# A change to a kernel

A Trainium2 kernel in raw Bass. Each change is traced through the code before it is run; then its result is given, and at the end why.

## The inputs

The reference program's inputs, by name, type and shape:

~~~text
L0_attn_a_x_in: float32 [8, 512, 128]
L0_attn_a_W_in: float32 [128, 256]
L0_attn_a_W_x: float32 [128, 160]
L0_attn_a_W_dt: float32 [128, 128]
L0_attn_a_b_dt: float32 [128]
L0_attn_a_A_log: float32 [128, 16]
L0_attn_a_D_param: float32 [128]
L0_attn_a_W_out: float32 [128, 128]
L0_attn_a_ln_g: float32 [128]
L0_attn_a_ln_b: float32 [128]
L0_attn_b_Wq: float32 [128, 128]
L0_attn_b_Wk: float32 [128, 128]
L0_attn_b_Wv: float32 [128, 128]
L0_attn_b_Wo: float32 [128, 128]
L0_attn_b_bo: float32 [128]
L0_ffn_w_gate: float32 [352, 128]
L0_ffn_w_up: float32 [352, 128]
L0_ffn_w_down: float32 [128, 352]
L1_attn_a_Wq: float32 [128, 1024]
L1_attn_a_Wk: float32 [128, 1024]
L1_attn_a_Wv: float32 [128, 1024]
L1_attn_a_Wo: float32 [1024, 128]
L1_attn_a_Wf: float32 [128, 16]
L1_attn_a_bf: float32 [16]
L1_attn_a_Wg: float32 [128, 1024]
L1_attn_a_qnw: float32 [1024]
L1_attn_a_knw: float32 [1024]
L1_attn_a_onw: float32 [64]
L1_attn_a_kconv_w: float32 [1024, 4]
L1_attn_a_vconv_w: float32 [1024, 4]
L1_attn_b_qkv_w: float32 [384, 128]
L1_attn_b_qkv_b: float32 [384]
L1_attn_b_out_w: float32 [128, 128]
L1_attn_b_out_b: float32 [128]
L1_ffn_weight: float32 [128, 128]
~~~

## The kernel

This version passes the check below. Parts that the changes do not touch are left out, as marked.

~~~python
from collections import namedtuple
from contextlib import ExitStack
import concourse.bass as bass
from concourse import mybir
F32 = mybir.dt.float32
BF16 = mybir.dt.bfloat16
I32 = mybir.dt.int32
ALU = mybir.AluOpType
ACT = mybir.ActivationFunctionType
AX_X = mybir.AxisListType.X
P = 128
D = 128
B = 8
T = 512
NT = T // P
N_STATE = 16
FF = 352
FQ = 16
FB = FF // FQ
KF = 3
HEADS_A = 16
DH_A = 64
GA = HEADS_A // 2
TAPS = 4
WIN = 2
# ... lines 26 to 30 left out
LATE = 2
# ... lines 32 to 59 left out
    def sb(self, name, shape, dt=F32):
        return self.stack.enter_context(self.nc.sbuf_tensor(f"{self.name}_{name}", shape, dt))
    def ps(self, name, shape, dt=F32):
        return self.stack.enter_context(self.nc.psum_tensor(f"{self.name}_ps_{name}", shape, dt))
    def sems(self, names):
        found = {n: self.nc.alloc_semaphore(f"{self.name}_{n}") for n in names.split()}
        self.used += found.values()
        return named(**found)
# ... lines 68 to 78 left out
def pipeline_pairs(engine, step, number=B):
# ... lines 80 to 187 left out
        scale = st.sb("scale", [P, nblk])
# ... lines 189 to 278 left out
def ssm_stages(nc, w, X, XN):
    with Stage(nc, "ssm") as outer:
# ... lines 281 to 401 left out
        with Stage(nc, "scan") as st:
            PAIRS = N_STATE // 2
# ... lines 404 to 520 left out
        with Stage(nc, "ln_ssm") as st:
# ... lines 522 to 527 left out
            with st.block() as block:
# ... lines 529 to 551 left out
                def _(dve):
# ... lines 553 to 559 left out
                    def scale(n):
# ... lines 561 to 572 left out
def ffn0_stages(nc, w, X):
    XB = P // FQ
    PAIRS = B // 2
    def widen(t, n):
        return t.rearrange("p (n o) -> p n o", o=1).broadcast_to([P, t.shape[1], n])
    with Stage(nc, "ffn") as outer:
        XQ = outer.sb("xq", [P, B, T])
        with Stage(nc, "fx") as st:
            TOK = 2 * NT
            NB = TOK * XB
            RING = 3
# ... lines 584 to 586 left out
            ssq, var, lnv, rough, v1, v2, rstd = (st.sb(n, [P, PAIRS, TOK]) for n in ("ssq", "var", "lnv", "rough", "v1", "v2", "rstd"))
# ... lines 588 to 590 left out
            with st.block() as block:
                @block.tensor
                def _(pe):
                    def center(g):
                        k, before = g % PAIRS, g - RING
# ... lines 596 to 600 left out
                        for t in range(TOK):
                            n, at = 2 * k + t // NT, t % NT * P
# ... lines 603 to 707 left out
        with Stage(nc, "fh") as st:
# ... lines 709 to 720 left out
            def real(j):
                return 0 <= j < G
            with st.block() as block:
                @block.tensor
                def _(pe):
# ... lines 726 to 733 left out
                    def turn(j):
                        pe.wait_ge(s.hq, j + 1)
                        pe.wait_ge(s.ht, 2 * j)
                        for c in range(KF):
                            cols = min(P, FF - c * P)
# ... lines 739 to 762 left out
                def _(act):
                    def gated(j):
# ... lines 765 to 921 left out
def norm_ffn1_stage(nc, w, X, out=None):
    HALF = B // 2
    with Stage(nc, "sf") as st:
# ... lines 925 to 932 left out
        with st.block() as block:
# ... lines 934 to 994 left out
            def _(dve):
# ... lines 996 to 1002 left out
                def scale(n):
# ... lines 1004 to 1029 left out
def forgetting_attention_stages(nc, w, X, XN):
    ncum_rows = nc.dram_tensor("ncum_rows", (P, KF, T), BF16, kind="Internal").ap()
    with Stage(nc, "fa") as outer:
        loaded, stored = outer.sems("loaded stored")
        held = named(
            wp=outer.sb("wp", [P, GA, 4, P]), wo=outer.sb("wo", [P, GA, P]), vec=outer.sb("vec", [P, GA, 3 + 2 * TAPS]), nc=outer.sb("nc", [P, KF, T], BF16), cr=[outer.sb(f"cr{k}", [P, T], BF16) for k in range(3)], mhl=outer.sb("mhl", [P, NT, 2, DH_A], BF16),
# ... lines 1036 to 1039 left out
def forget_gates(nc, w, XN, ncum_rows, held):
    with Stage(nc, "fg") as st:
        fps = st.ps("f", [P, T])
        ab, e, ln, mn, ng, cum, r1, r2, ones = (st.sb(n, [P, T]) for n in ("ab", "e", "ln", "mn", "ng", "cum", "r1", "r2", "ones"))
        NC, CR, MHL = held.nc, held.cr, held.mhl
        s = st.sems("ones zero made f ab e ln mn ng cum hi r1 mid r2 lo put")
        with st.block() as block:
# ... lines 1047 to 1072 left out
            def _(dve):
# ... lines 1074 to 1081 left out
                dve.memset(MHL[:, :, :, 0:3], 1.0).then_inc(s.made, 1)
# ... lines 1083 to 1087 left out
                dve.tensor_tensor(ng[:, :], ln[:, :], mn[:, :], ALU.subtract).then_inc(s.ng, 1)
                dve.wait_ge(s.ng, 1)
                dve.tensor_tensor_scan(cum[:, :], ones[:, :], ng[:, :], 0.0, ALU.mult, ALU.add).then_inc(s.cum, 1)
                dve.wait_ge(s.cum, 1)
                dve.tensor_copy(NC[:, 0, :], cum[:, :]).then_inc(s.hi, 1)
                dve.wait_ge(s.hi, 1)
                dve.tensor_tensor(r1[:, :], cum[:, :], NC[:, 0, :], ALU.subtract).then_inc(s.r1, 1)
                dve.wait_ge(s.r1, 1)
                dve.tensor_copy(NC[:, 1, :], r1[:, :]).then_inc(s.mid, 1)
                dve.wait_ge(s.mid, 1)
                dve.tensor_tensor(r2[:, :], r1[:, :], NC[:, 1, :], ALU.subtract).then_inc(s.r2, 1)
                dve.wait_ge(s.r2, 1)
                dve.tensor_copy(NC[:, 2, :], r2[:, :]).then_inc(s.lo, 1)
def forget_units(nc, w, X, XN, ncum_rows, held):
# ... lines 1102 to 1108 stand in the diff
    CUT = T // FOLD
    rows_dram = nc.dram_tensor("rms_rows", (U // WIN + 4, 96, CUT), F32, kind="Internal").ap()
    roots_dram = rows_dram.rearrange("j (r s) c -> j r (s c)", s=FOLD)
    def real(u):
        return 0 <= u < U
    def seen(u, each=1):
        return each * min(max(u, 0), U)
    def windows(i):
        q, o = i // WIN + 3, i // WIN - 1
        return (q if 0 <= q < U // WIN else None), (o if 0 <= o < U // WIN else None)
    def folded(j):
        return 32 * (min(j, U // WIN) + max(j - 4, 0))
    def rows_of(q, o):
        return slice(0 if q is not None else 64, 96 if o is not None else 64)
    with Stage(nc, "fu") as st:
        wp, wo, vec = held.wp, held.wo, held.vec
        qw, ow = st.sb("qw", [P, GA]), st.sb("ow", [P, GA])
        KV = st.sb("kv", [P, 2, T])
        VS = [st.sb(f"vs{k}", [P, T]) for k in range(2)]
        K = [st.sb(f"ks{k}", [P, T]) for k in range(KR)]
# ... lines 1129 to 1141 stand in the diff
        SG = st.sb("sg", [P, T])
        OG = [st.sb(f"og{k}", [P, T]) for k in range(2)]
        MS = st.sb("ms", [96, T])
        VAR, ROOT, STEP1, STEP2 = (st.sb(n, [96, CUT]) for n in ("var", "root", "step1", "step2"))
# ... lines 1146 to 1164 stand in the diff
                sp.wait_ge(held.loaded, 16 * (GA + 2))
                sp.wait_ge(held.stored, 16)
                for i in range(-AHEAD, U + OUT + 2):
                    u = i + 2
                    if real(u):
                        n, g = divmod(u, GA)
                        sp.wait_ge(s.sc, seen(u - 2, 3))
                        for h in range(2):
                            row = HEADS_A * n + 2 * g + h
                            sp.dma_start(CR[u % 3][64 * h:64 * h + KF, :], ncum_rows[row, :, :]).then_inc(crs[u % 3], 16)
                        sp.wait_ge(s.put, 16 * (u // WIN + 1))
                        sp.wait_ge(s.qn, u)
                        sp.wait_ge(s.kn, u)
                        for j in range(2):
                            for h in range(2):
                                row = ROWS * j + 2 * (u % WIN) + h
                                sp.dma_start(RB[head(h), j, :], roots_dram[u // WIN, row:row + 1, :].broadcast_to([64, T])).then_inc(s.rb, 16)
                    if i % WIN == 1 and windows(i - 3) != (None, None):
                        j, r = (i - 3) // WIN + 3, rows_of(*windows(i - 3))
                        sp.wait_ge(s.r, j + 1)
                        sp.wait_ge(s.put, 16 * j)
                        sp.dma_start(rows_dram[j, r, :], R[j % 2][r, :]).then_inc(s.put, 16)
# ... lines 1187 to 1193 left out
                    if i % WIN == 1 and windows(i - 1) != (None, None):
# ... lines 1195 to 1198 left out
                        for g in range(3):
                            if g < 2 and r.start == 0:
                                sp.dma_start(VAR[32 * g:32 * g + 32, :], MS[32 * g:32 * g + ROWS, :]).then_inc(s.fold, 16)
                            elif g == 2 and r.stop == 96:
                                for h in range(2):
                                    sp.dma_start(VAR[64 + 16 * h:80 + 16 * h, :], MS[64 + ROWS * h:64 + ROWS * h + WIN, :]).then_inc(s.fold, 16)
                for k in range(3):
                    sp.wait_ge(crs[k], 32 * len(range(k, U, 3)))
                sp.wait_ge(s.rb, 64 * U)
                sp.wait_ge(s.ro, 32 * U)
            @block.tensor
            def _(pe):
                def scores(b, blocks):
                    k, q, cr = KN[b % 3], QN[b % 3], CR[b % 3]
                    for t, at in blocks:
                        for h in range(2):
                            pe.matmul(sps[:, h, at:at + T - t * P], k[head(h), t * P:(t + 1) * P], q[head(h), t * P:T], start=(at == 0), stop=False)
                    pe.wait_ge(s.rr, b + 1)
                    for t, at in blocks:
                        for h in range(2):
                            pe.matmul(sps[:, h, at:at + T - t * P], cr[head(h), t * P:(t + 1) * P], RR[head(h), t * P:T], start=False, stop=False)
                    for t, at in blocks:
                        for j in range(2):
                            for h in range(2):
                                m = pe.matmul(sps[:, h, at:at + P], w.eye2[head(h), j, :], w.past2[head(h), j, :], start=False, stop=(j == 1 and t == blocks[-1][0]))
                    m.then_inc(s.sc, 1)
                def maximum(u, blocks):
# ... lines 1226 to 1232 stand in the diff
                    for t, at in blocks:
                        for j in range(2):
# ... lines 1235 to 1372 stand in the diff
                        act.wait_ge(s.fold, folded(q))
                        act.activation(MS[0:64, :], ssps[0:64, :], ACT.Identity, bias=w.eps_rms[0:64, 0:1]).then_inc(s.msq, 1)
                    if o is not None:
                        act.wait_ge(s.so, WIN * o + WIN)
                        act.wait_ge(s.fold, folded(o + 4))
                        for k, cols in THIRDS:
# ... lines 1379 to 1431 stand in the diff
                        dve.wait_ge(s.sc, seen(u - 2, 3))
# ... lines 1433 to 1498 stand in the diff
                pool.tensor_tensor(qw[:, :], vec[:, :, 0], vec[:, :, 1], ALU.mult).then_inc(s.set, 1)
                pool.wait_ge(s.set, 1)
                pool.tensor_scalar(qw[:, :], qw[:, :], 0.5 * DH_A ** -0.5, None, ALU.mult).then_inc(s.set, 1)
# ... lines 1502 to 1532 stand in the diff
                        pool.wait_ge(s.ya, j + 1)
                        pool.tensor_tensor(e, y, y, ALU.mult).then_inc(s.yb, 1)
                        pool.wait_ge(s.yb, j + 1)
                        pool.tensor_tensor(e, e, x, ALU.mult).then_inc(s.yc, 1)
                        pool.wait_ge(s.yc, j + 1)
# ... lines 1538 to 1547 stand in the diff
                        pool.tensor_tensor(e, e, x, ALU.mult).then_inc(s.yf, 1)
                        pool.wait_ge(s.yf, j + 1)
                        pool.tensor_scalar(f, e, 0.375, -1.25, ALU.mult, ALU.add).then_inc(s.yg, 1)
                        pool.wait_ge(s.yg, j + 1)
                        pool.tensor_tensor(f, f, e, ALU.mult).then_inc(s.yh, 1)
                        pool.wait_ge(s.yh, j + 1)
                        pool.tensor_scalar(f, f, 1.875, None, ALU.add).then_inc(s.yi, 1)
# ... lines 1555 to 1564 stand in the diff
        V = outer.sb("v", [P, B, T])
        stack = [outer.sb(f"stack{n}", [64 + ROPE_ROWS, HEADS_B // 2, T], BF16) for n in "qk"]
        parts = [outer.sb(n, [P, 2, B, T], BF16) for n in ("hi", "mid", "lo")]
        un = [outer.sb(f"un{k}", [P, 2, T]) for k in range(2)]
        first = outer.sems("first").first
        rope_project(nc, w, XN, V, parts_dram, stack, first, parts, un)
        rope_attend(nc, w, X, V, parts_dram, stack, first, parts, un)
def load_stack(sp, stack, parts_dram, n, pairs, sem):
    for r, (kp, qp) in enumerate(ROPE_ORDER):
        for j, part in ((0, qp), (1, kp)):
            src = parts_dram[part, j, :, n, :].rearrange("(p e d) t -> e d p t", e=2, d=DH_B)
# ... lines 1576 to 1578 left out
def rope_project(nc, w, XN, V, parts_dram, stack, first, parts, un):
    with Stage(nc, "rp") as st:
# ... lines 1581 to 1584 left out
        rb, rot, d1 = ([st.sb(f"{n}{k}", [P, 2, T]) for k in range(2)] for n in ("rb", "rot", "d1"))
        sq, cl, ln = (st.sb(n, [P, 2, T]) for n in ("sq", "cl", "ln"))
        s = st.sems("main comp v vc ra rb rot sq ss cl ln r un hi d1 mid lo put put0")
        def real(n):
            return 0 <= n < B
        with st.block() as block:
            @block.sync
            def _(sp):
                def put(n, sem):
# ... lines 1594 to 1688 left out
def rope_attend(nc, w, X, V, parts_dram, stack, first, parts, un):
    ROWS = ROPE_ROWS
    PAIRS = HEADS_B // 2
    GROUPS = HEADS_B // 4
    STEPS = GROUPS * NT
    U = 2 * STEPS
    LOAD = 16 * 4 * len(ROPE_ORDER)
    with Stage(nc, "rt") as st:
# ... lines 1697 to 1702 left out
        RING = 3
        sps = [st.ps(f"s{k}", [P, 2, T]) for k in range(RING)]
# ... lines 1705 to 1708 left out
        rest = [st.sb(f"rest{k}", [P, 2, T]) for k in range(LATE)]
# ... lines 1710 to 1714 left out
        with st.block() as block:
# ... lines 1716 to 1755 left out
            def _(pe):
                def scores(n, k, i):
                    q4, t = divmod(k, NT)
                    u = U * n + 2 * k + i
                    pe.wait_ge(s.exp, max(u - RING + 1, 0))
                    for e in range(2):
                        rows = slice(64 * e, 64 * e + ROWS)
                        m = pe.matmul(sps[u % RING][:, e, :], stack[1][rows, 2 * q4 + i, t * P:(t + 1) * P], stack[0][rows, 2 * q4 + i, :], start=True, stop=True)
                    m.then_inc(s.sc, 1)
                def values(n, k):
                    q4, t = divmod(k, NT)
                    pe.wait_ge(s.exp, U * n + 2 * k + 2)
                    if t == 0:
                        pe.wait_ge(s.osb, GROUPS * n + q4)
                        pe.wait_ge(s.va, NT * n + NT)
                    for j in range(4):
                        m = pe.matmul(ops[32 * j:32 * j + 32, :], va[:, t, 4 * q4 + j, :], pr[k % 2][j // 2][:, j % 2, :], start=(t == 0), stop=(t == NT - 1))
                    m.then_inc(s.pv, 1)
# ... lines 1774 to 1859 left out
def hybrid_kernel(nc, d, out, stop=99):
    Stage.opened.clear()
    with Stage(nc, "w") as st:
        X = st.sb("X", [P, B, T])
        XN = st.sb("XN", [P, B, T])
# ... lines 1865 to 1879 left out
        sems = st.sems("early loaded passed")
# ... lines 1881 to 1896 left out
        lo, hi = stop if isinstance(stop, tuple) else (0, stop)
# ... lines 1898 to 1901 left out
def constants():
# ... lines 1903 to 1908 left out
    head, low = np.arange(P) // DH_A, np.arange(P) % DH_A
# ... lines 1910 to 1940 left out
def layouts(x, i):
# ... lines 1942 to 1959 left out
    cols = [i["L1_attn_a_qnw"].reshape(GA, P, 1), i["L1_attn_a_knw"].reshape(GA, P, 1), np.broadcast_to(onw[None, :, None], (GA, P, 1)),
# ... lines 1961 to 1983 left out
~~~

## The check

Each version is built for the chip and then run in the instruction-level simulator with its race detector on. The run must end, and the outputs must be finite and agree with the reference within bounds. A version can fail by a data race, a semaphore race, a deadlock, NaN or inf, wrong values, a read of memory that it has not written, or a refusal by the build. The simulator fills memory that was never written with NaN and refuses most reads of bytes that still belong to an earlier tile.

## Change 1, to the kernel above

~~~diff
--- before.py
+++ after.py
@@ -1102,7 +1102,8 @@
     U = B * GA
     AHEAD = 4 * WIN
     OUT = WIN + 2
-    KR, VR, NR = 7, 8, 6
+    NEAR = 2
+    KR, VR, NR = 7, 3, 6
     THIRDS = ((0, slice(0, 171)), (1, slice(171, 342)), (3, slice(342, T)))
     ROWS = 2 * WIN
     FOLD = 32 // ROWS
@@ -1129,13 +1130,16 @@
         Q = [st.sb(f"qs{k}", [P, T]) for k in range(KR)]
         VT = [st.sb(f"vt{k}", [P, NT, P]) for k in range(VR)]
         NUM = [st.sb(f"num{k}", [P, T]) for k in range(NR)]
-        Q2, K2, N2 = (st.sb(n, [P, T]) for n in ("sqq", "sqk", "sqn"))
+        Q2 = [st.sb(f"sqq{k}", [P, T]) for k in range(2)]
+        K2, N2 = st.sb("sqk", [P, T]), st.sb("sqn", [P, T])
         P0 = [st.sb(f"p0{k}", [P, 2, T]) for k in range(2)]
         P13, P2 = st.sb("p13", [P, 2, T]), st.sb("p2", [P, 2, T // 2])
+        DS = st.sb("ds", [P, 2, T - P])
         RB, RO = st.sb("rb", [P, 2, T]), st.sb("ro", [P, T])
         QN = [st.sb(f"qn{k}", [P, T]) for k in range(3)]
         KN = [st.sb(f"kn{k}", [P, T]) for k in range(3)]
-        QM, KM = st.sb("qm", [P, T], BF16), st.sb("km", [P, T], BF16)
+        QM = [st.sb(f"qm{k}", [P, T], BF16) for k in range(2)]
+        KM = [st.sb(f"km{k}", [P, T], BF16) for k in range(2)]
         CR, MHL = held.cr, held.mhl
         RR = st.sb("rr", [P, T], BF16)
         nm = st.sb("nm", [P, NT, 2])
@@ -1146,19 +1150,17 @@
         R = [st.sb(f"r{k}", [96, CUT]) for k in range(2)]
         kvps, sps, mps = (st.ps(n, [P, 2, T]) for n in ("kv", "s", "m"))
         nps, ssps = st.ps("n", [P, T]), st.ps("ss", [P, T])
-        s = st.sems("set kvp tap t1 t2 cv th sk sv vt vc qp qc q2 k2 sa so dsq msq mso fold bits ya yb yc yd y1 ye yf yg yh yi r rb ro put cr0 cr1 cr2 qn kn qm km "
-                    "mx red hi ml rt rr sc ex pv d1 d2 ds n2 nc gp tg sg gated og wo x")
+        s = st.sems("set kp vp tapk tapv k1 k2 k3 v1 v2 v3 thk thv sk sv vt vc qp qc q2 kk sa so dsq msq mso fold bits ya yb yc yd y1 ye yf yg yh yi r rb ro put "
+                    "cr0 cr1 cr2 qn kn qm km mx red hi ml rt rr sc ex pv d1 d2 ds n2 nc gp tg sg gated og wo x")
         crs = (s.cr0, s.cr1, s.cr2)
         def head(h):
             return slice(64 * h, 64 * h + 64)
-        def second(a):
-            return a % 2 == 1 and a < AHEAD - 2
-        def projected(a, j):
-            return ((nps[:, :], sps[:, 1, :])[j]) if second(a) else kvps[:, j, :]
-        def taken(a):
-            return P13 if second(a) else KV
-        def emptied(a):
-            return max(a - 1, 0) if a < AHEAD - 1 else a
+        def place(a):
+            return 1 if a % 2 == 1 and a < AHEAD - NEAR else 0
+        def vacated(a):
+            return max(a - 1, 0) if a <= AHEAD - NEAR else a
+        def cleared(e):
+            return AHEAD - NEAR if e == 0 else 0
         with st.block() as block:
             @block.sync
             def _(sp):
@@ -1226,7 +1228,7 @@
                     cr = CR[u % 3]
                     for t, at in blocks:
                         for h in range(2):
-                            pe.matmul(mps[:, h, at:at + (t + 1) * P], QM[head(h), t * P:(t + 1) * P], KM[head(h), 0:(t + 1) * P], start=(at == 0), stop=False)
+                            pe.matmul(mps[:, h, at:at + (t + 1) * P], QM[u % 2][head(h), t * P:(t + 1) * P], KM[u % 2][head(h), 0:(t + 1) * P], start=(at == 0), stop=False)
                     for t, at in blocks:
                         for h in range(2):
                             pe.matmul(mps[:, h, at:at + (t + 1) * P], w.pick[head(h), :], cr[head(h), 0:(t + 1) * P], start=False, stop=False)
@@ -1235,138 +1237,155 @@
                             for h in range(2):
                                 m = pe.matmul(mps[:, h, at + t * P:at + (t + 1) * P], w.eye2[head(h), j, :], w.mask2[head(h), j, :], start=False, stop=(j == 1 and t == blocks[-1][0]))
                     m.then_inc(s.mx, 1)
-                def values(b, blocks):
-                    for t, p in blocks:
+                def values(p):
+                    for t, e in ((0, P0[p % 2]), (1, P13[:, :, 0:3 * P]), (3, P13[:, :, 3 * P:T]), (2, P2)):
                         for h in range(2):
-                            m = pe.matmul(nps[head(h), t * P:T], VT[b % VR][:, t, head(h)], p[:, h, :], start=(t == 0), stop=(t == 2))
+                            m = pe.matmul(nps[head(h), t * P:T], VT[p % VR][:, t, head(h)], e[:, h, :], start=(t == 0), stop=(t == 2))
                     m.then_inc(s.pv, 1)
+                def denominators(p, k, alone):
+                    first, rest = P0[p % 2], DS
+                    pe.matmul(ssps[96:P, 0:P], w.seld[:, 0, k, :], first[:, 0, 0:P], start=(k == 0), stop=False)
+                    pe.matmul(ssps[96:P, P:T], w.seld[:, 0, k, :], rest[:, 0, :], start=False, stop=False)
+                    pe.matmul(ssps[0:32, 0:P], w.seld[:, 1, k, :], first[:, 1, 0:P], start=(k == 0 and alone), stop=False)
+                    for q, cols in THIRDS:
+                        at = slice(max(cols.start, P), cols.stop)
+                        v = pe.matmul(ssps[32 * q:32 * q + 32, at], w.seld[:, 1, k, :], rest[:, 1, at.start - P:at.stop - P], start=(k == 0 and alone and q == 1), stop=(k == WIN - 1))
+                    v.then_inc(s.so, 1)
                 pe.wait_ge(held.loaded, 16 * (GA + 2))
-                for i in range(-AHEAD, U + OUT + 2):
-                    a, d, m, b, p, c, o = i + AHEAD, i + AHEAD - 1, i + 1, i, i - 1, i - OUT, i - OUT - 1
+                for i in range(-AHEAD, U + OUT + 3):
+                    a, d, e, f, m, b, p, c, o = i + AHEAD, i + AHEAD - 1, i + NEAR, i + NEAR - 1, i + 1, i, i - 1, i - OUT, i - OUT - 2
+                    if real(a):
+                        n, g = divmod(a, GA)
+                        pe.wait_ge(s.sk, vacated(a))
+                        pe.matmul(kvps[:, place(a), :], wp[:, g, 1, :], XN[:, n, :], start=True, stop=True).then_inc(s.kp, 1)
+                    if real(o) and o % 2:
+                        g = o % GA
+                        pe.wait_ge(s.red, seen(b + 1, 4))
+                        pe.wait_ge(s.og, o + 1)
+                        pe.matmul(mps[:, 0, :], wo[:, g - 1, :], OG[0][:, :], start=True, stop=False)
+                        pe.matmul(mps[:, 0, :], wo[:, g, :], OG[1][:, :], start=False, stop=True).then_inc(s.wo, 1)
+                    if real(a) or real(c):
+                        pe.wait_ge(s.ex, seen(b, 3))
+                    if real(c):
+                        n, g = divmod(c, GA)
+                        pe.wait_ge(s.sg, c)
+                        pe.matmul(sps[:, 1, :], wp[:, g, 3, :], XN[:, n, :], start=True, stop=True).then_inc(s.gp, 1)
+                    if real(a):
+                        n, g = divmod(a, GA)
+                        pe.wait_ge(s.q2, a)
+                        pe.matmul(sps[:, 0, :], wp[:, g, 0, :], XN[:, n, :], start=True, stop=True).then_inc(s.qp, 1)
+                    if real(b):
+                        pe.wait_ge(s.ml, b + 1)
+                        for t in range(NT):
+                            k = pe.transpose(mps[:, 1, :].bitcast(BF16)[:, t * P:(t + 1) * P], MHL[:, t, :, :].rearrange("p h c -> p (h c)"), w.identb[:, :])
+                        k.then_inc(s.rt, 1)
+                    if real(e):
+                        n, g = divmod(e, GA)
+                        pe.wait_ge(s.sk, cleared(e))
+                        pe.wait_ge(s.sv, e)
+                        pe.matmul(kvps[:, 1, :], wp[:, g, 2, :], XN[:, n, :], start=True, stop=True).then_inc(s.vp, 1)
+                    if real(f):
+                        pe.wait_ge(s.sv, f + 1)
+                        pe.wait_ge(s.vc, f)
+                        pe.wait_ge(s.nc, seen(p))
+                        for t in range(NT):
+                            k = pe.transpose(nps[:, t * P:(t + 1) * P], VS[f % 2][:, t * P:(t + 1) * P], w.ident[:, :])
+                        k.then_inc(s.vt, 1)
                     if real(b):
                         pe.wait_ge(s.qn, b + 1)
                         pe.wait_ge(s.kn, b + 1)
                         pe.wait_ge(crs[b % 3], 32 * (b // 3 + 1))
-                        pe.wait_ge(s.q2, seen(a))
-                        pe.wait_ge(s.sg, seen(c))
+                        pe.wait_ge(s.q2, seen(a + 1))
+                        pe.wait_ge(s.sg, seen(c + 1))
                         scores(b, ((0, 0),))
                     if real(m):
                         pe.wait_ge(s.qm, m + 1)
                         pe.wait_ge(s.km, m + 1)
                         pe.wait_ge(crs[m % 3], 32 * (m // 3 + 1))
-                        pe.wait_ge(s.rr, m)
-                        pe.wait_ge(s.vc, seen(d))
-                        pe.wait_ge(s.x, seen(o) // 2)
+                        pe.wait_ge(s.rr, seen(b + 1))
+                        pe.wait_ge(s.x, seen(o + 1) // 2)
                         maximum(m, ((3, 0),))
-                    if real(a):
-                        n, g = divmod(a, GA)
-                        pe.wait_ge(s.sk, emptied(a))
-                        pe.wait_ge(s.sv, emptied(a))
-                        for j in range(2):
-                            pe.matmul(projected(a, j), wp[:, g, 1 + j, :], XN[:, n, :], start=True, stop=True).then_inc(s.kvp, 1)
+                    if real(p):
+                        pe.wait_ge(s.vc, seen(f + 1))
+                        pe.wait_ge(s.ex, 3 * p + 3)
+                        pe.wait_ge(s.nc, p)
+                        values(p)
                     if real(b):
                         pe.wait_ge(s.ex, 3 * b + 1)
                         scores(b, ((1, 0), (3, 3 * P)))
                     if real(m):
                         pe.wait_ge(s.red, 4 * m + 1)
                         maximum(m, ((0, 0), (2, P)))
-                    if real(b):
-                        pe.wait_ge(s.vc, b + 1)
-                        pe.wait_ge(s.nc, b)
-                        values(b, ((0, P0[b % 2]),))
-                        pe.wait_ge(s.ex, 3 * b + 2)
-                        scores(b, ((2, 0),))
-                    if real(m):
-                        pe.wait_ge(s.red, 4 * m + 3)
-                        maximum(m, ((1, 0),))
                     k = d % WIN
                     if real(d):
                         pe.wait_ge(s.q2, d + 1)
-                        pe.wait_ge(s.k2, d + 1)
+                        pe.wait_ge(s.kk, d + 1)
                         pe.wait_ge(s.msq, d // WIN)
                     if real(p):
                         pe.wait_ge(s.n2, p + 1)
                         pe.wait_ge(s.ds, p + 1)
                         pe.wait_ge(s.mso, p // WIN)
                     if real(d):
-                        pe.matmul(ssps[0:32, :], w.selq[:, k, :], Q2[:, :], start=(k == 0), stop=(k == WIN - 1 and not real(p)))
+                        pe.matmul(ssps[0:32, :], w.selq[:, k, :], Q2[d % 2][:, :], start=(k == 0), stop=(k == WIN - 1 and not real(p)))
                         pe.matmul(ssps[32:64, :], w.selk[:, k, :], K2[:, :], start=(k == 0), stop=(k == WIN - 1 and not real(p))).then_inc(s.sa, 1)
                     if real(p):
                         pe.matmul(ssps[64:96, :], w.selo[:, k, :], N2[:, :], start=(k == 0), stop=(k == WIN - 1))
-                        pe.matmul(ssps[96:P, :], w.seld[:, 0, k, :], P0[p % 2][:, 0, :], start=(k == 0), stop=False)
-                        for q, cols in THIRDS:
-                            v = pe.matmul(ssps[32 * q:32 * q + 32, cols], w.seld[:, 1, k, :], P0[p % 2][:, 1, cols], start=(k == 0 and q < 2 and not real(d)), stop=(k == WIN - 1))
-                        v.then_inc(s.so, 1)
-                    if real(a) or real(c):
-                        pe.wait_ge(s.ex, seen(b + 1, 3))
-                    if real(a):
-                        n, g = divmod(a, GA)
-                        pe.wait_ge(s.q2, a)
-                        pe.matmul(sps[:, 0, :], wp[:, g, 0, :], XN[:, n, :], start=True, stop=True).then_inc(s.qp, 1)
-                    if real(c):
-                        n, g = divmod(c, GA)
-                        pe.wait_ge(s.sg, c)
-                        pe.matmul(sps[:, 1, :], wp[:, g, 3, :], XN[:, n, :], start=True, stop=True).then_inc(s.gp, 1)
-                    if real(d):
-                        pe.wait_ge(s.red, seen(m + 1, 4))
-                        pe.wait_ge(s.vc, d)
-                        pe.wait_ge(s.sv, d + 1)
-                        for t in range(NT):
-                            k = pe.transpose(mps[:, 1, t * P:(t + 1) * P], VS[d % 2][:, t * P:(t + 1) * P], w.ident[:, :])
-                        k.then_inc(s.vt, 1)
-                    if real(o) and o % 2:
-                        g = o % GA
-                        pe.wait_ge(s.red, seen(m + 1, 4))
-                        pe.wait_ge(s.x, o // 2)
-                        pe.wait_ge(s.og, o + 1)
-                        pe.matmul(mps[:, 0, :], wo[:, g - 1, :], OG[0][:, :], start=True, stop=False)
-                        pe.matmul(mps[:, 0, :], wo[:, g, :], OG[1][:, :], start=False, stop=True).then_inc(s.wo, 1)
+                        denominators(p, k, not real(d))
                     if real(b):
                         pe.wait_ge(s.ex, 3 * b + 2)
-                        values(b, ((1, P13[:, :, 0:3 * P]), (3, P13[:, :, 3 * P:T])))
-                        pe.wait_ge(s.ex, 3 * b + 3)
-                        values(b, ((2, P2),))
+                        scores(b, ((2, 0),))
                     if real(m):
-                        pe.wait_ge(s.vc, seen(d + 1))
-                        pe.wait_ge(s.ml, m + 1)
-                        for t in range(NT):
-                            k = pe.transpose(mps[:, 1, :].bitcast(BF16)[:, t * P:(t + 1) * P], MHL[:, t, :, :].rearrange("p h c -> p (h c)"), w.identb[:, :])
-                        k.then_inc(s.rt, 1)
+                        pe.wait_ge(s.red, 4 * m + 3)
+                        maximum(m, ((1, 0),))
             @block.scalar
             def _(act):
                 act.wait_ge(held.loaded, 16 * (GA + 2))
                 for i in range(-AHEAD, U + OUT + 1):
-                    a, d, m, b, p, c, u = i + AHEAD, i + AHEAD - 1, i + 1, i, i - 1, i - OUT, i + 2
+                    a, e, f, b, p, c, u = i + AHEAD, i + NEAR, i + NEAR - 1, i, i - 1, i - OUT, i + 2
                     q, o = windows(i - 1) if i % WIN == 1 else (None, None)
-                    def tanhs():
-                        if real(a):
-                            act.wait_ge(s.cv, 2 * a + 2)
-                            if second(a):
-                                act.activation(projected(a, 0), taken(a)[:, 0, :], ACT.Tanh, scale=0.5)
-                                act.activation(projected(a, 1), taken(a)[:, 1, :], ACT.Tanh, scale=0.5).then_inc(s.th, 1)
-                            else:
-                                act.activation(kvps[:, :, :], KV[:, :, :], ACT.Tanh, scale=0.5).then_inc(s.th, 1)
-                    def queries():
-                        if real(a):
-                            act.wait_ge(s.qp, a + 1)
-                            act.wait_ge(s.qn, seen(a - KR + 1))
-                            act.activation(Q[a % KR][:, :], sps[:, 0, :], ACT.Copy).then_inc(s.qc, 1)
-                            act.wait_ge(s.sa, a)
-                            act.activation(Q2[:, :], sps[:, 0, :], ACT.Square).then_inc(s.q2, 1)
-                    def gates():
-                        if real(c):
-                            act.wait_ge(s.gp, c + 1)
-                            act.wait_ge(s.gated, c)
-                            act.activation(SG[:, :], sps[:, 1, :], ACT.Tanh, scale=0.5).then_inc(s.tg, 1)
+                    def tap(a, j, at, ready, done):
+                        act.wait_ge(ready, a + 1)
+                        last = 3 + TAPS * j + TAPS - 1
+                        act.activation(KV[:, at, :], kvps[:, at, :], ACT.Copy, scale=vec[:, a % GA, last:last + 1]).then_inc(done, 1)
+                    def tanh(a, at, ready, done):
+                        act.wait_ge(ready, a + 1)
+                        act.activation(kvps[:, at, :], KV[:, at, :], ACT.Tanh, scale=0.5).then_inc(done, 1)
                     if real(p):
-                        act.wait_ge(s.pv, 3 * p + 3)
-                        act.wait_ge(s.so, p)
-                        act.activation(N2[:, :], nps[:, :], ACT.Square).then_inc(s.n2, 1)
-                        act.wait_ge(s.og, seen(p - NR + 1))
-                        act.activation(NUM[p % NR][:, :], nps[:, :], ACT.Copy).then_inc(s.nc, 1)
+                        act.wait_ge(s.sc, 3 * p + 3)
+                        act.wait_ge(s.pv, p)
+                        act.wait_ge(s.ds, p)
+                        act.activation(P2[:, :, :], sps[:, :, 0:T // 2], ACT.Exp).then_inc(s.ex, 1)
+                    if real(a):
+                        act.wait_ge(s.sk, vacated(a))
+                        tap(a, 0, place(a), s.kp, s.tapk)
+                    if real(c):
+                        act.wait_ge(s.gp, c + 1)
+                        act.wait_ge(s.gated, c)
+                        act.activation(SG[:, :], sps[:, 1, :], ACT.Tanh, scale=0.5).then_inc(s.tg, 1)
+                    if real(a):
+                        act.wait_ge(s.qp, a + 1)
+                        act.wait_ge(s.qn, seen(a - KR + 1))
+                        act.activation(Q[a % KR][:, :], sps[:, 0, :], ACT.Copy).then_inc(s.qc, 1)
+                        act.wait_ge(s.sa, max(a - 1, 0))
+                        act.activation(Q2[a % 2][:, :], sps[:, 0, :], ACT.Square).then_inc(s.q2, 1)
+                    if real(b):
+                        act.wait_ge(s.rt, b + 1)
+                        act.wait_ge(s.sc, 3 * b)
+                        act.activation(RR[:, :], mps[:, 1, :].bitcast(BF16)[:, 0:T], ACT.Copy).then_inc(s.rr, 1)
+                    if real(e):
+                        act.wait_ge(s.sk, cleared(e))
+                        act.wait_ge(s.sv, e)
+                        tap(e, 1, 1, s.vp, s.tapv)
+                    if real(f):
+                        act.wait_ge(s.vt, f + 1)
+                        act.wait_ge(s.pv, seen(f - VR + 1))
+                        act.activation(VT[f % VR][:, :, :].rearrange("p t c -> p (t c)"), nps[:, :], ACT.Copy).then_inc(s.vc, 1)
+                    if real(a):
+                        tanh(a, place(a), s.k3, s.thk)
                     if real(b):
                         act.wait_ge(s.sc, 3 * b + 1)
                         act.wait_ge(s.so, seen(b - 1))
+                        act.wait_ge(s.pv, seen(b - 1))
                         act.activation(P0[b % 2][:, :, :], sps[:, :, :], ACT.Exp).then_inc(s.ex, 1)
                     if q is not None:
                         act.wait_ge(s.sa, WIN * q + WIN)
@@ -1379,53 +1398,74 @@
                             act.activation(MS[64:96, cols], ssps[32 * k:32 * k + 32, cols], ACT.Square, scale=RMS_EPS ** 0.5).then_inc(s.dsq, 1)
                         act.wait_ge(s.dsq, 4 * o + 3)
                         act.activation(MS[64:64 + WIN, 0:342], ssps[96:96 + WIN, 0:342], ACT.Square, scale=RMS_EPS ** 0.5).then_inc(s.dsq, 1)
-                    if real(a):
-                        act.wait_ge(s.sk, emptied(a))
-                        act.wait_ge(s.sv, emptied(a))
-                        for j in range(2):
-                            act.wait_ge(s.kvp, 2 * a + j + 1)
-                            tap = 3 + TAPS * j + TAPS - 1
-                            act.activation(taken(a)[:, j, :], projected(a, j), ACT.Copy, scale=vec[:, a % GA, tap:tap + 1]).then_inc(s.tap, 1)
+                    if real(p):
+                        act.wait_ge(s.pv, p + 1)
+                        act.wait_ge(s.so, p)
+                        act.activation(N2[:, :], nps[:, :], ACT.Square).then_inc(s.n2, 1)
+                        act.wait_ge(s.og, seen(p - NR + 1))
+                        act.activation(NUM[p % NR][:, :], nps[:, :], ACT.Copy).then_inc(s.nc, 1)
+                    if real(e):
+                        tanh(e, 1, s.v3, s.thv)
                     if real(b):
                         act.wait_ge(s.sc, 3 * b + 2)
+                        act.wait_ge(s.pv, b)
                         act.wait_ge(s.ds, b)
                         act.activation(P13[:, :, :], sps[:, :, :], ACT.Exp).then_inc(s.ex, 1)
-                        act.wait_ge(s.sc, 3 * b + 3)
-                        act.activation(P2[:, :, :], sps[:, :, 0:T // 2], ACT.Exp).then_inc(s.ex, 1)
                     if real(u):
-                        act.wait_ge(s.mx, seen(u, 3))
+                        act.wait_ge(s.mx, seen(u - 1, 3))
                         act.wait_ge(s.qn, u + 1)
-                        act.activation(QM[:, :], QN[u % 3][:, :], ACT.Copy).then_inc(s.qm, 1)
+                        act.activation(QM[u % 2][:, :], QN[u % 3][:, :], ACT.Copy).then_inc(s.qm, 1)
                         act.wait_ge(s.kn, u + 1)
-                        act.activation(KM[:, :], KN[u % 3][:, :], ACT.Copy).then_inc(s.km, 1)
-                    def transposed():
-                        if real(d):
-                            act.wait_ge(s.vt, d + 1)
-                            act.wait_ge(s.pv, seen(d - VR + 1, 3))
-                            act.activation(VT[d % VR][:, :, :].rearrange("p t c -> p (t c)"), mps[:, 1, :], ACT.Copy).then_inc(s.vc, 1)
-                    if not real(m):
-                        queries()
-                        transposed()
-                        tanhs()
-                        gates()
-                    else:
-                        tanhs()
-                        queries()
-                        gates()
-                        transposed()
-                    if real(m):
-                        act.wait_ge(s.rt, m + 1)
-                        act.wait_ge(s.sc, 3 * m)
-                        act.activation(RR[:, :], mps[:, 1, :].bitcast(BF16)[:, 0:T], ACT.Copy).then_inc(s.rr, 1)
+                        act.activation(KM[u % 2][:, :], KN[u % 3][:, :], ACT.Copy).then_inc(s.km, 1)
             @block.vector
             def _(dve):
                 dve.wait_ge(held.loaded, 16 * (GA + 2))
-                for i in range(-AHEAD, U + OUT + 2):
-                    a, m, c, o, u = i + AHEAD, i + 1, i - OUT, i - OUT - 1, i + 2
+                for i in range(-AHEAD, U + OUT + 3):
+                    a, e, m, b, c, o, u = i + AHEAD, i + NEAR, i + 1, i, i - OUT, i - OUT - 1, i + 2
+                    q, v = windows(i - 1) if i % WIN == 1 else (None, None)
+                    def tap(a, j, k, at, before, done):
+                        dve.wait_ge(before, a + 1)
+                        w = 3 + TAPS * k + TAPS - 1 - j
+                        acc = KV[:, at, j:T]
+                        dve.scalar_tensor_tensor(acc, kvps[:, at, 0:T - j], vec[:, a % GA, w:w + 1], acc, ALU.mult, ALU.add).then_inc(done, 1)
+                    if real(b):
+                        dve.wait_ge(s.mx, 3 * b + 3)
+                        dve.tensor_reduce(nm[:, 1, :], mps[:, :, 0:2 * P], AX_X, ALU.max, negate=True).then_inc(s.red, 1)
+                        dve.wait_ge(s.red, 4 * b + 4)
+                        dve.wait_ge(s.rt, b)
+                        dve.tensor_copy(MHL[:, :, :, 3], nm[:, :, :]).then_inc(s.hi, 1)
+                        dve.wait_ge(s.hi, b + 1)
+                        dve.tensor_tensor(MHL[:, :, :, 4], nm[:, :, :], MHL[:, :, :, 3], ALU.subtract).then_inc(s.ml, 1)
+                    if real(a):
+                        tap(a, 1, 0, place(a), s.tapk, s.k1)
+                    if real(o - 1) and i % 2:
+                        n = (o - 1) // GA
+                        dve.wait_ge(s.wo, (o - 1) // 2 + 1)
+                        dve.tensor_tensor(X[:, n, :], X[:, n, :], mps[:, 0, :], ALU.add).then_inc(s.x, 1)
+                    if real(a):
+                        tap(a, 2, 0, place(a), s.k1, s.k2)
+                    if real(c):
+                        dve.wait_ge(s.tg, c + 1)
+                        dve.scalar_tensor_tensor(SG[:, :], SG[:, :], 1.0, sps[:, 1, :], ALU.add, ALU.mult).then_inc(s.sg, 1)
+                    if real(a):
+                        tap(a, 3, 0, place(a), s.k2, s.k3)
+                    if real(e):
+                        tap(e, 1, 1, 1, s.tapv, s.v1)
+                        tap(e, 2, 1, 1, s.v1, s.v2)
                     if real(m):
                         dve.wait_ge(s.mx, 3 * m + 1)
                         dve.wait_ge(s.ml, m)
                         dve.tensor_reduce(nm[:, 3, :], mps[:, :, :], AX_X, ALU.max, negate=True).then_inc(s.red, 1)
+                    if real(e):
+                        tap(e, 3, 1, 1, s.v2, s.v3)
+                    if v is not None:
+                        dve.wait_ge(s.dsq, 4 * (v + 1))
+                        dve.wait_ge(s.msq, min(v + 5, U // WIN))
+                        dve.scalar_tensor_tensor(MS[64:96, :], ssps[64:96, :], 1e-30, MS[64:96, :], ALU.add, ALU.add).then_inc(s.mso, 1)
+                    if real(a):
+                        dve.wait_ge(s.thk, a + 1)
+                        dve.wait_ge(s.kn, seen(a - KR + 1))
+                        dve.scalar_tensor_tensor(K[a % KR][:, :], kvps[:, place(a), :], 1.0, KV[:, place(a), :], ALU.add, ALU.mult).then_inc(s.sk, 1)
                     if real(u):
                         dve.wait_ge(s.rb, 64 * (u + 1))
                         dve.wait_ge(s.set, 4)
@@ -1433,66 +1473,24 @@
                         dve.wait_ge(s.qm, seen(u - 2))
                         dve.wait_ge(s.qc, u + 1)
                         dve.scalar_tensor_tensor(QN[u % 3][:, :], Q[u % KR][:, :], qw[:, u % GA:u % GA + 1], RB[:, 0, :], ALU.mult, ALU.mult).then_inc(s.qn, 1)
-                    q, v = windows(i - 1) if i % WIN == 1 else (None, None)
-                    if v is not None:
-                        dve.wait_ge(s.dsq, 4 * (v + 1))
-                        dve.wait_ge(s.msq, min(v + 5, U // WIN))
-                        dve.scalar_tensor_tensor(MS[64:96, :], ssps[64:96, :], 1e-30, MS[64:96, :], ALU.add, ALU.add).then_inc(s.mso, 1)
-                    def tap(j, k, before, done):
-                        dve.wait_ge(before, 2 * a + k + 1)
-                        at = 3 + TAPS * k + TAPS - 1 - j
-                        acc = taken(a)[:, k, j:T]
-                        dve.scalar_tensor_tensor(acc, projected(a, k)[:, 0:T - j], vec[:, a % GA, at:at + 1], acc, ALU.mult, ALU.add).then_inc(done, 1)
-                    if real(a):
-                        tap(1, 0, s.tap, s.t1)
-                        tap(1, 1, s.tap, s.t1)
-                        if v is None:
-                            tap(2, 0, s.t1, s.t2)
-                    if real(m):
-                        dve.wait_ge(s.mx, 3 * m + 2)
-                        dve.tensor_reduce(nm[:, 0, :], mps[:, :, 0:P], AX_X, ALU.max, negate=True).then_inc(s.red, 1)
-                        dve.tensor_reduce(nm[:, 2, :], mps[:, :, P:T], AX_X, ALU.max, negate=True).then_inc(s.red, 1)
-                    if real(a):
-                        if v is not None:
-                            tap(2, 0, s.t1, s.t2)
-                        tap(2, 1, s.t1, s.t2)
-                        tap(3, 0, s.t2, s.cv)
-                        tap(3, 1, s.t2, s.cv)
-                    if real(m):
-                        dve.wait_ge(s.mx, 3 * m + 3)
-                        dve.tensor_reduce(nm[:, 1, :], mps[:, :, 0:2 * P], AX_X, ALU.max, negate=True).then_inc(s.red, 1)
-                        dve.wait_ge(s.red, 4 * m + 4)
-                        dve.wait_ge(s.rt, m)
-                        dve.tensor_copy(MHL[:, :, :, 3], nm[:, :, :]).then_inc(s.hi, 1)
-                        dve.wait_ge(s.hi, m + 1)
-                        dve.tensor_tensor(MHL[:, :, :, 4], nm[:, :, :], MHL[:, :, :, 3], ALU.subtract).then_inc(s.ml, 1)
+                    if real(e):
+                        dve.wait_ge(s.thv, e + 1)
+                        dve.wait_ge(s.vt, max(e - 1, 0))
+                        dve.scalar_tensor_tensor(VS[e % 2][:, :], kvps[:, 1, :], 1.0, KV[:, 1, :], ALU.add, ALU.mult).then_inc(s.sv, 1)
                     if real(o):
                         dve.wait_ge(s.gated, o + 1)
                         dve.wait_ge(s.ro, 32 * (o + 1))
                         dve.wait_ge(s.wo, o // 2)
                         dve.scalar_tensor_tensor(OG[o % 2][:, :], NUM[o % NR][:, :], ow[:, o % GA:o % GA + 1], RO[:, :], ALU.mult, ALU.mult).then_inc(s.og, 1)
+                    if real(m):
+                        dve.wait_ge(s.mx, 3 * m + 2)
+                        dve.tensor_reduce(nm[:, 0, :], mps[:, :, 0:P], AX_X, ALU.max, negate=True).then_inc(s.red, 1)
+                        dve.tensor_reduce(nm[:, 2, :], mps[:, :, P:T], AX_X, ALU.max, negate=True).then_inc(s.red, 1)
                     if q is not None or v is not None:
                         j, r = (i - 1) // WIN + 3, slice(0, rows_of(q, v).stop)
                         dve.wait_ge(s.fold, folded(j + 1))
                         dve.wait_ge(s.r, j)
                         dve.tensor_scalar(ROOT[r, :].bitcast(I32), VAR[r, :].bitcast(I32), 1, 0x7fffffff, ALU.logical_shift_right, ALU.bitwise_xor).then_inc(s.bits, 1)
-                    def keys():
-                        if real(a):
-                            dve.wait_ge(s.th, a + 1)
-                            dve.wait_ge(s.kn, seen(a - KR + 1))
-                            dve.wait_ge(s.vt, a - 1 if a > 0 else 0)
-                            dve.scalar_tensor_tensor(K[a % KR][:, :], projected(a, 0), 1.0, taken(a)[:, 0, :], ALU.add, ALU.mult).then_inc(s.sk, 1)
-                            dve.scalar_tensor_tensor(VS[a % 2][:, :], projected(a, 1), 1.0, taken(a)[:, 1, :], ALU.add, ALU.mult).then_inc(s.sv, 1)
-                    def gates():
-                        if real(c):
-                            dve.wait_ge(s.tg, c + 1)
-                            dve.scalar_tensor_tensor(SG[:, :], SG[:, :], 1.0, sps[:, 1, :], ALU.add, ALU.mult).then_inc(s.sg, 1)
-                    keys()
-                    gates()
-                    if real(o) and o % 2:
-                        n = o // GA
-                        dve.wait_ge(s.wo, o // 2 + 1)
-                        dve.tensor_tensor(X[:, n, :], X[:, n, :], mps[:, 0, :], ALU.add).then_inc(s.x, 1)
             @block.gpsimd
             def _(pool):
                 pool.wait_ge(held.loaded, 16 * (GA + 2))
@@ -1502,31 +1500,34 @@
                 pool.tensor_scalar(ow[:, :], vec[:, :, 2], 0.25, None, ALU.mult).then_inc(s.set, 1)
                 pool.memset(SG[:, :], 0.0).then_inc(s.set, 1)
                 for i in range(-AHEAD, U + OUT + 1):
-                    d, b, c, u = i + AHEAD - 1, i, i - OUT, i + 2
+                    d, p, c, u = i + AHEAD - 1, i - 1, i - OUT, i + 2
+                    if real(p):
+                        pool.wait_ge(s.ex, 3 * p + 2)
+                        pool.wait_ge(s.so, p)
+                        pool.tensor_tensor(DS[:, :, :], P0[p % 2][:, :, P:T], P13[:, :, 0:3 * P], ALU.add).then_inc(s.d1, 1)
+                        pool.wait_ge(s.d1, p + 1)
+                        pool.wait_ge(s.ex, 3 * p + 3)
+                        tail = DS[:, :, P:3 * P]
+                        pool.tensor_tensor(tail, tail, P2[:, :, :], ALU.add).then_inc(s.d2, 1)
+                        pool.wait_ge(s.d2, p + 1)
+                        tail = DS[:, :, 2 * P:3 * P]
+                        pool.tensor_tensor(tail, tail, P13[:, :, 3 * P:T], ALU.add).then_inc(s.ds, 1)
                     if real(d):
                         pool.wait_ge(s.sk, d + 1)
                         pool.wait_ge(s.sa, d)
-                        pool.tensor_tensor(K2[:, :], K[d % KR][:, :], K[d % KR][:, :], ALU.mult).then_inc(s.k2, 1)
+                        pool.tensor_tensor(K2[:, :], K[d % KR][:, :], K[d % KR][:, :], ALU.mult).then_inc(s.kk, 1)
                     if real(u):
                         pool.wait_ge(s.rb, 64 * (u + 1))
                         pool.wait_ge(s.sc, seen(u - 2, 3))
                         pool.wait_ge(s.km, seen(u - 2))
                         pool.tensor_tensor(KN[u % 3][:, :], K[u % KR][:, :], RB[:, 1, :], ALU.mult).then_inc(s.kn, 1)
-                    if real(b):
-                        pool.wait_ge(s.ex, 3 * b + 2)
-                        pool.wait_ge(s.pv, 3 * b + 1)
-                        tail = P0[b % 2][:, :, P:T]
-                        pool.tensor_tensor(tail, tail, P13[:, :, 0:3 * P], ALU.add).then_inc(s.d1, 1)
-                        pool.wait_ge(s.d1, b + 1)
-                        pool.wait_ge(s.ex, 3 * b + 3)
-                        tail = P0[b % 2][:, :, 2 * P:T]
-                        pool.tensor_tensor(tail, tail, P2[:, :, :], ALU.add).then_inc(s.d2, 1)
-                        pool.wait_ge(s.d2, b + 1)
-                        tail = P0[b % 2][:, :, 3 * P:T]
-                        pool.tensor_tensor(tail, tail, P13[:, :, 3 * P:T], ALU.add).then_inc(s.ds, 1)
-                    q, o = windows(i - 1) if i % WIN == 1 else (None, None)
+                    if real(c):
+                        pool.wait_ge(s.sg, c + 1)
+                        pool.wait_ge(s.nc, c + 1)
+                        pool.tensor_tensor(NUM[c % NR][:, :], NUM[c % NR][:, :], SG[:, :], ALU.mult).then_inc(s.gated, 1)
+                    q, o = windows(i - 2) if i % WIN == 0 else (None, None)
                     if q is not None or o is not None:
-                        j, r = (i - 1) // WIN + 3, slice(0, rows_of(q, o).stop)
+                        j, r = (i - 2) // WIN + 3, slice(0, rows_of(q, o).stop)
                         x, y, e, f = VAR[r, :], ROOT[r, :], STEP1[r, :], STEP2[r, :]
                         pool.wait_ge(s.bits, j + 1)
                         pool.tensor_scalar(y, y, ROOT_SCALE, None, ALU.mult).then_inc(s.ya, 1)
@@ -1538,10 +1539,6 @@
                         pool.tensor_scalar(e, e, -0.5, 1.5, ALU.mult, ALU.add).then_inc(s.yd, 1)
                         pool.wait_ge(s.yd, j + 1)
                         pool.tensor_tensor(y, y, e, ALU.mult).then_inc(s.y1, 1)
-                    q, o = windows(i - 2) if i % WIN == 0 else (None, None)
-                    if q is not None or o is not None:
-                        j, r = (i - 2) // WIN + 3, slice(0, rows_of(q, o).stop)
-                        x, y, e, f = VAR[r, :], ROOT[r, :], STEP1[r, :], STEP2[r, :]
                         pool.wait_ge(s.y1, j + 1)
                         pool.tensor_tensor(e, y, y, ALU.mult).then_inc(s.ye, 1)
                         pool.wait_ge(s.ye, j + 1)
@@ -1555,10 +1552,6 @@
                         pool.wait_ge(s.yi, j + 1)
                         pool.wait_ge(s.put, 16 * max(j - 1, 0))
                         pool.tensor_tensor(R[j % 2][r, :], y, f, ALU.mult).then_inc(s.r, 1)
-                    if real(c):
-                        pool.wait_ge(s.sg, c + 1)
-                        pool.wait_ge(s.nc, c + 1)
-                        pool.tensor_tensor(NUM[c % NR][:, :], NUM[c % NR][:, :], SG[:, :], ALU.mult).then_inc(s.gated, 1)
 def rope_attention_stages(nc, w, X, XN):
     parts_dram = nc.dram_tensor("rope_parts", (3, 2, P, B, T), BF16, kind="Internal").ap()
     with Stage(nc, "ra") as outer:
~~~

### Trace

**Step 1. The hunks.**
- Constants: `NEAR = 2`, `VR` 8 to 3.
- Buffers: `Q2`, `QM`, `KM` doubled; new `DS`.
- Semaphores: K and V get separate chains (`kp/vp`, `tapk/tapv`, `k1..k3`, `v1..v3`, `thk/thv`). `kk` replaces the old meaning of `k2`.
- `place` chooses the `kvps`/`KV` half; `vacated` and `cleared` give the counts of the `sk` waits.
- PE: one `values(p)` a pair behind, new `denominators`, V projected at `e=i+2`, V transposes moved to `nps`, `wo` at `i-6`.
- ACT, DVE: reordered to match; P2's exp slips to the next trip.
- Pool: sums go into `DS`; both root halves run on even trips.

**Step 2. Space and names.** `VT` gives back 5×2048 = 10240 bytes per partition. Added: `Q2` 2048, `DS` 2·384·4 = 3072, `QM`/`KM` 2048, in all 7168. The stage shrinks. PSUM stays at 2+2+2+1+1 = 8 banks. `kk` is raised by Pool and awaited by PE. `k2` is raised only by the K tap. The list holds 70 semaphores, under the 256 on the core, of which some are reserved.

**Step 3. kvps halves.** Does K collide with V at the handover?
- a=0 and 1 take halves 0 and 1. a=2 waits sk≥1, a=3 sk≥2, a=5 sk≥4 (a=3 done).
- a=6 (i=-2) is in half 0 and waits sk≥5, so a=4 is out. a=7 waits 7.
- V e=0, also i=-2, waits `cleared(0)`=6, so K(5), the last in half 1, is read. Later V wait `sv, e`.
- ACT's `tap` repeats these waits before writing `KV`. ACT's tanh waits k3/v3, the end of a waited chain, before overwriting `kvps`.

Each half has one ordered chain.

**Step 4. nps, now shared by transposes and values.** Trip i: transposes of f=i+1 wait `s.nc, seen(p)`, so NUM(i-2) is read. ACT copies to VT and raises vc. `values(p)` waits `s.vc, seen(f + 1)`. ACT reads N2/NUM and raises nc. At i=1: f=2, nc≥0, vc≥3, values(0). At i=2: nc≥1. At i=63 f is not real and values(62) waits nc≥62. With three VT slots, VT[f%3] held f-3=i-2, and ACT waits pv≥f-2=i-1, which is values(i-2) done. `pv` now rises once per pair and the waits are in that unit.

**Step 5. sps and the exponentials.** P2(p) is read at the start of ACT's trip i after sc≥3p+3; PE reuses `sps` only after `s.ex, seen(b, 3)`, the same value. That wait sits under `real(a) or real(c)`: a is real to i=55 and c from i=4, so every scoring trip is covered. `scores(b)` waits q2≥a+1 and sg≥c+1.
- P2's write waits pv≥p and ds≥p: both readers of the old P2 are done.
- P13's write waits pv≥b and ds≥b.
- P0[b%2] waits so and pv ≥ b-1, covering pair b-2; Pool's read precedes that `so` through ds.

**Step 6. DS and denominators.** DS columns stand for 128..511. P13's 384 columns add at 0, P2's 256 at 128, P13's last 128 at 256: all lengths match. Pool waits so≥p before overwriting DS.
- Could the split lose a partial sum? Quadrant 3: the k=0 write of columns 0:128 has start, which clears the bits of the whole bank × quadrant, as the Trainium skill's PSUM page states; columns 128:512 then overwrite, and head 1's 342:512 add.
- Quadrant 0, d real: selq started all 512 columns, so both pieces add. Alone: columns 0:128 start, 128:171 overwrite.
- Quadrant 1 alone starts at q==1.
- Slices of `rest`: 0:43, 43:214, 214:384, in range. The sums are right.

**Step 7. mps.** nm1(b) is reduced at the start of DVE trip i from mx=3b+3, made in PE trip i-1. Then ml, rt into half 1, RR. `maximum(m)` waits rr≥b+1 and x≥(o+1)//2. `wo` writes half 0 after red≥4(b+1).

The old `pe.wait_ge(s.x, o // 2)` before `wo` is gone. Can wo overwrite a sum DVE still reads? While m is real, the previous `maximum` waited for x. After i=62 it no longer runs: wo at 65, 67, 69 has `s.og, o + 1`. For i=65, o=59, og≥60 comes from DVE trip 64, whose OG follows trip 63's X add in DVE's queue. DVE is strict FIFO on the TensorE page. Is a later increment proof that the earlier read ended? That page states FIFO, not completion order in so many words. In the passing code, though, PE waits only for q2 of the Square to free `sps` from the Copy just before it on ACT. The X add also lies a whole trip earlier, with taken waits in between (OG waits gated and ro). Not a failure on this evidence.

The next X add waits for wo, so X's read-modify-write is also chained. OG[o%2] waits wo≥o//2.

**Step 8. Other rings.**
- Q2[a%2] waits sa≥a-1: a-2 was read.
- QM/KM wait mx≥3(u-1): maximum(u-2) is done.
- VS[e%2] waits vt≥e-1.
- K and Q waits are unchanged: a-6 against seven slots.
- `ssps`: at i=3 PE waits msq≥5 and mso≥1, both raised on trip 3 from sa/so of PE trip 2.

**Step 9. Deadlock, middle trip i=11.** PE: kp needs sk 19 (DVE trip 10); wo needs og 6 (trip 10) and red 48 (DVE's first work, fed by PE trip 10); gp/qp need ex 33 (ACT's first work); rt needs ml 12; vp needs sv 13 (trip 10); transposes and VT; scores; max3; values; scores 1,3; max 0,2 after DVE's nm3; ssps after N2, ds, kk.
- ACT's order P2, tapk, gate, Q, RR, tapv, VT, tanh, P0, windows, N2, tanh V, P13 asks for PE work already passed. tanh V needs v3, which lies after nm3 and needs only max3.
- DVE's QN waits rb from SP, which waits sc≥33 (PE trip 10) and put of an earlier trip.
- Pool: R(j) is still made on even trips and stored by SP one trip later; bits come from the odd trip before. DS needs ex 33, K2 sk 18.

No cycle. Some SP lines (1187–1193, 1195–1198) are left out; they are unchanged, and the counts of og, r and put keep their meaning.

**Step 10. Last trips.** PE wo for o=63 is at i=69, DVE adds it at i=69, and both ranges end at 70. c=63 is at 67, within ACT and Pool's 68. p=63 is at i=64.

**Step 11. Weighing.** No fault survives. Riskiest is `wo` into `mps[:, 0]` in the tail; `pe.wait_ge(s.og, o + 1)` covers it through DVE's order. Next is `nps`, closed by `pe.wait_ge(s.nc, seen(p))` and `pe.wait_ge(s.vc, seen(f + 1))`. The forecast is a pass.

Verdict before the run: it passes the check (chance of passing: 83 in 100).

### Result

The version passed the check.

## Why change 1 passed

A near version failed with a data race:

~~~text
PsumBankConflict: PSUM bank conflict (core 0): Activation READ(fu1_ps_s) and the earlier PE WRITE(fu1_ps_s) both use PSUM bank 3, partitions 0-31, and nothing orders them: the earlier instruction is PE instruction #7359 and engine Activation is only synchronized with PE instructions through #7358.
Prior Instruction I-15321 :  PE Matmult wait:S[fu1_ex]>=192 out=[dt.float32@fu1_ps_s_set+512:[[1024, 128], [1, 512]]] in=[dt.float32@w1_XN_set+3584:[[4096, 128], [1, 512]], dt.float32@fa1_wp_set+3456:[[4096, 128], [1, 128]]] start_tensor_calc=True stop_tensor_calc=True tile_size=(128, 128) tile_position=(0, 0)  update:S[fu1_gp]++1
[cut]
~~~

From that version to this one:

~~~diff
--- before.py
+++ after.py
@@ -1269,4 +1269,5 @@
                     if real(c):
                         n, g = divmod(c, GA)
+                        pe.wait_ge(s.sg, c)
                         pe.matmul(sps[:, 1, :], wp[:, g, 3, :], XN[:, n, :], start=True, stop=True).then_inc(s.gp, 1)
                     if real(a):
~~~

The easiest break is the gate projection into `sps[:, 1, :]` in the tail. For `i` up to 63, `scores(b)` waits `pe.wait_ge(s.sg, seen(c + 1))`. That frees the bank before the next gate. From `i` = 64 `b` is not real, and `s.ex` stays at 192, which says nothing about the gates. Gate 60 is still covered by trip 63's `scores`, and gates 61 and 63 follow a `wo` whose `pe.wait_ge(s.og, o + 1)` needs an OG that DVE issues after its read of the gate before. Gate 62 comes on an even trip with no `wo`, so only `pe.wait_ge(s.sg, c)` holds that matmul back.

The near version lacks that line. Its message gives a PE write waiting `S[fu1_ex]>=192` and updating `fu1_gp`. `XN` offset 3584 = 7·512 gives n = 7. `wp` offset 3456 = 27·128 = (4·6 + 3)·128 gives g = 6, slice 3. So c = 62, at `i` = 66. The Activation read is not named; it is likely the tanh of gate 61, ordered only behind gate 61's own matmul.

With the line, gate 62 waits sg≥62. DVE raises that after its own read of gate 61, which waited tg≥62, so ACT's read is over too. The deciding rule comes from the code and the message. The Trainium skill's PSUM page adds that a TensorE write and a ScalarE read of one bank and quadrant must not overlap.

On a chip. No chip run of this version is shown, and a pass in the simulator leaves that open.

The trace in hindsight. The forecast was right, but no step closes the riskiest place. Step 5 rests `sps[:, 1, :]` on "scores(b) waits q2≥a+1 and sg≥c+1", which does not run after `i` = 63, and `pe.wait_ge(s.sg, c)` is never quoted. Step 10 names "c=63 is at 67" without asking what orders it.

Step 9 is false in "K2 sk 18": Pool waits `s.sk, d + 1` with d = 18, so 19, raised on DVE trip 10; no cycle follows.

Step 7's doubt about `wo` at 65, 67 and 69 is settled for the checker only: this run reported no race. Step 9 leans on unchanged SP lines that are left out.

To carry over. When a pipelined PSUM bank gets its reuse wait from another block's guard, run the drain trips where that block is no longer real. Check that the writer itself waits for the last reader of the previous item.
